# Multi-head attention added in parallel to a capacity-limited mixture of experts

A Trainium2 kernel in raw Bass, and a series of changes to it. Each change is traced through the code, then its result is given.

The kernel runs three blocks in turn: `project_and_route` normalises the tokens, projects q, k and v, computes the shared expert and scatters tokens into `xbuf`; `run_experts` works through 32 experts two at a time; `attend` runs 32 heads (two batches of 16) of 16 query tiles each. Inside a block every engine has its own instruction stream, and semaphore counts alone order the streams. In `attend` the tensor engine fills PSUM banks with scores, transposes, value products and output projections, the scalar engine takes exponentials and copies, and the vector engine adds each projected tile into `acc`. Meanwhile gpsimd gathers each token's expert rows into `rows`, adds them to the shared part and writes the result to `scr["rest"]`. After each batch's last head the sync engine loads `rest` tile by tile, the vector engine adds it to `acc`, and the tile is stored.

## The inputs

The reference program's inputs, by name, type and shape:

~~~text
L0_attn_x: float32 [2, 2048, 256]
L0_attn_W_Q: float32 [16, 64, 256]
L0_attn_b_Q: float32 [16, 64]
L0_attn_W_K: float32 [16, 64, 256]
L0_attn_b_K: float32 [16, 64]
L0_attn_W_V: float32 [16, 64, 256]
L0_attn_b_V: float32 [16, 64]
L0_attn_W_O: float32 [16, 256, 64]
L0_attn_b_O: float32 [256]
L0_ffn_router_weight: float32 [32, 256]
L0_ffn_e_score_correction_bias: float32 [32]
L0_ffn_gate_up_proj: float32 [32, 256, 256]
L0_ffn_down_proj: float32 [32, 256, 128]
L0_ffn_shared_gate: float32 [512, 256]
L0_ffn_shared_up: float32 [512, 256]
L0_ffn_shared_down: float32 [256, 512]
~~~

## The kernel

This version passes the check below. Parts that the changes do not touch are left out, as marked.

~~~python
from contextlib import ExitStack
import concourse.bass as bass
from concourse import mybir
F32 = mybir.dt.float32
F32R = mybir.dt.float32r
BF16 = mybir.dt.bfloat16
U32 = mybir.dt.uint32
ALU = mybir.AluOpType
ACT = mybir.ActivationFunctionType
AX = mybir.AxisListType
P = 128
B, T, D = 2, 2048, 256
TOK = B * T
NT = TOK // P
DK = D // P
H, DH = 16, 64
E, K = 32, 8
I, SI = 128, 512
CAP = 512
LIMIT, SCALE, EPS = 7.0, 2.5, 1e-5
CH = 512
NC = TOK // CH
TPC = CH // P
NS = T // P
SLOTS = E * CAP
def wait_pos(eng, sem, value):
    if not isinstance(value, int) or value > 0:
        eng.wait_ge(sem, value)
def wait_apart(eng, sem, value, passed):
    if isinstance(value, int):
        wait_pos(eng, sem, value)
    else:
        eng.wait_ge(sem, value)
        eng.sem_inc(passed, 1)
class Memory:
    def __init__(self, nc, stack, tag):
        self.nc, self.stack, self.tag = nc, stack, tag
    def sb(self, name, shape, dt=F32):
        return self.stack.enter_context(self.nc.sbuf_tensor(f"{self.tag}_{name}", shape, dt))
    def ps(self, name, shape, dt=F32):
        return self.stack.enter_context(self.nc.psum_tensor(f"{self.tag}_{name}", shape, dt))
    def sem(self, name):
        return self.stack.enter_context(self.nc.semaphore(f"{self.tag}_{name}"))
    def sems(self, name, n):
        return [self.sem(f"{name}{i}") for i in range(n)]
def project_and_route(nc, io, scr, keep):
    with ExitStack() as stack:
# ... lines 48 to 126 left out
        base_stored = m.sem("base_stored")
        sp_waits, pool_waits = m.sem("sp_waits"), m.sem("pool_waits")
        block = stack.enter_context(nc.Block())
        XG = NT // 4
        ZR = SLOTS // P // 4
        N_WEIGHTS = 12
        def qk_units(c):
            for u in range(H):
                yield c * H + u, u, u % 2, u // 2
        @block.sync
        def _(sp):
            for g in range(4):
                sp.dma_start(x_sb[:, g * XG:(g + 1) * XG, :],
                             io["x"][g * XG * P:(g + 1) * XG * P, :].rearrange("(t p) d -> p t d", p=P)
                             ).then_inc(x_loaded[g], 16)
            for dst, src in ((wr, io["wr"]), (wq, io["wq"]), (wk, io["wk"]), (wv, io["wv"]), (wg, io["wg"]),
                             (wu, io["wu"]), (wd, io["wd"])):
                sp.dma_start(dst[:, :, :], src).then_inc(weights_loaded, 16)
            sp.dma_start(bq[:, :], io["bq"]).then_inc(weights_loaded, 16)
            sp.dma_start(bk[:, :], io["bk"]).then_inc(weights_loaded, 16)
            sp.dma_start(bv[:, :], io["bv"].partition_broadcast(P)).then_inc(weights_loaded, 16)
            sp.dma_start(bo[:, :], io["bo"].partition_broadcast(P)).then_inc(weights_loaded, 16)
            sp.dma_start(eb[:, :], io["eb"].partition_broadcast(P)).then_inc(weights_loaded, 16)
            sp.wait_ge(zero_made, 1)
            for g in range(ZR):
                sp.dma_start(scr["xbuf"].rearrange("(g p r) d -> g p (r d)", p=P, r=4)[g], zeros[:, :]
                             ).then_inc(zero_stored, 16)
            sp.dma_start(scr["ye"][SLOTS:SLOTS + P, :], zeros[:, 0:D]).then_inc(zero_stored, 16)
            def store_qk(c):
                for n, u, is_key, pair in qk_units(c):
                    dst = scr["k" if is_key else "q"]
                    wait_apart(sp, qk_lo, n + 1, sp_waits)
                    for part, src in ((0, part_hi), (1, part_lo)):
                        sp.dma_start(dst[part, pair * P:(pair + 1) * P, bass.ds(c * CH, CH)],
                                     src[:, u % 4, :].bitcast(F32)).then_inc(qk_stored[u % 4], 16)
            with sp.Fori(0, NC) as c:
                store_qk(c)
            for t in range(NT):
                for half in range(2):
                    n = 2 * t + half
                    wait_apart(sp, v_lo, n + 1, sp_waits)
                    sp.dma_start(scr["v"][half * 8:half * 8 + 8, :, t, :].rearrange("h p c -> p h c"),
                                 v_parts[:, half, :, :, :].rearrange("p h a c -> p h (a c)").bitcast(F32)
                                 ).then_inc(v_stored[half], 16)
            with sp.Fori(0, NC) as c:
                wait_apart(sp, base_done, c + 1, sp_waits)
                sp.dma_start(scr["base"][:, bass.ds(c * TPC, TPC), :], base[:, :, :]).then_inc(base_stored, 16)
            for n in range(4):
                sp.wait_ge(qk_stored[n], NC * H // 4 * 32)
            for half in range(2):
                sp.wait_ge(v_stored[half], NT * 16)
            sp.wait_ge(base_stored, NC * 16)
            sp.wait_ge(zero_stored, (ZR + 1) * 16)
        @block.gpsimd
        def _(pool):
            ident, n = keep["ident"], 0
            nc.gpsimd.memset(ident[:, :], 0.0)
            nc.gpsimd.memset(earlier[:, :], 1.0)
            nc.gpsimd.memset(onesb[:, :], 1.0)
            nc.gpsimd.memset(minus_half[:, :], -0.5).then_inc(pool_step, 1)
            pool.wait_ge(pool_step, 1)
            nc.gpsimd.affine_select(out=ident[:, :], in_=ident[:, :], compare_op=ALU.not_equal, fill=1.0,
                                    base=0, pattern=[[-1, P]], channel_multiplier=1)
            nc.gpsimd.affine_select(out=earlier[:, :], in_=earlier[:, :], compare_op=ALU.is_gt, fill=0.0,
                                    base=0, pattern=[[1, P]], channel_multiplier=-1)
            nc.gpsimd.iota(ebase[:, :, :], pattern=[[0, NT], [CAP, E]], base=1, channel_multiplier=0,
                           allow_small_or_imprecise_dtypes=True).then_inc(consts_made, 1)
            for g in range(4):
                tiles = slice(g * XG, (g + 1) * XG)
                wait_apart(pool, moments_done, g + 1, pool_waits)
                nc.gpsimd.tensor_scalar(veps[:, tiles], moments[:, tiles, 1], EPS, None, ALU.add
                                        ).then_inc(pool_step, 1)
                wait_apart(pool, pool_step, g + 2, pool_waits)
                nc.gpsimd.tensor_tensor(rstd[:, tiles], veps[:, tiles], minus_half[:, tiles], ALU.pow
                                        ).then_inc(rstd_done, 1)
            pool.wait_ge(index_done, 1)
            pool.wait_ge(zero_stored, (ZR + 1) * 16)
            def scatter(i):
                for q in range(2):
                    wait_apart(pool, scattered[q], i * (K * 16), pool_waits)
                    nc.gpsimd.tensor_copy(stage_i[:, q, :], keep["index"][:, bass.ds(2 * i + q, 1), :]
                                          .rearrange("p a k -> p (a k)"))
                    nc.gpsimd.tensor_copy(stage_x[:, q, :], xn[:, bass.ds(2 * i + q, 1), :]
                                          .rearrange("p a d -> p (a d)")).then_inc(staged, 1)
                    wait_apart(pool, staged, 2 * i + q + 1, pool_waits)
                    for k in range(K):
                        nc.gpsimd.indirect_dma_start(
                            out=scr["xbuf"][:, :],
                            out_offset=bass.IndirectOffsetOnAxis(ap=stage_i[:, q, k:k + 1], axis=0),
                            in_=stage_x[:, q, :], in_offset=None,
                            bounds_check=SLOTS - 1, oob_is_err=False).then_inc(scattered[q], 16)
            scatter(0)
            with pool.Fori(1, NT // 2) as i:
                scatter(i)
            for q in range(2):
                pool.wait_ge(scattered[q], NT // 2 * K * 16)
        @block.scalar
        def _(act):
            for n in range(2 * NC):
                act.wait_ge(xt_ready, n + 1)
                nc.scalar.copy(xnT[:, n % 2, (n // 2) * CH:(n // 2 + 1) * CH], ps[:, n % 4, :]
                               ).then_inc(xnT_done, 1)
            for half in range(2):
                act.wait_ge(logits_done, half + 1)
                nc.scalar.activation(score[:, half * 16:half * 16 + 16, :],
                                     ps[:, 4 + half, :].rearrange("p (t e) -> p t e", e=E), ACT.Sigmoid
                                     ).then_inc(score_done, 1)
            def qk_high(c):
                for n, u, is_key, pair in qk_units(c):
                    bias = (bk if is_key else bq)[:, pair:pair + 1]
                    act.wait_ge(qk_ready, n + 1)
                    wait_pos(act, qk_stored[u % 4], (c * 4 + u // 4) * 32)
                    nc.scalar.activation(part_hi[:, u % 4, :], ps[:, 4 + u % 4, :], ACT.Identity, bias=bias
                                         ).then_inc(qk_hi, 1)
            qk_high(0)
            with act.Fori(1, NC) as c:
                qk_high(c)
            for n in range(2 * NT):
                act.wait_ge(v_summed, n + 1)
                wait_pos(act, v_stored[n % 2], (n // 2) * 16)
                nc.scalar.copy(v_parts[:, n % 2, :, 0, :],
                               v_sum[:, n % 2, :].rearrange("p (h c) -> p h c", c=DH)).then_inc(v_hi, 1)
            with act.Fori(0, NC) as c:
                for u in range(4):
                    act.wait_ge(gu_ready, c * 4 + u + 1)
                    nc.scalar.activation(silu_g[:, u % 2, :], ps[:, 2 * (u % 2), :], ACT.Silu
                                         ).then_inc(silu_done, 1)
        @block.vector
        def _(dve):
# ... lines 256 to 274 left out
            def link(ins):
                steps[0] += 1
                ins.then_inc(route_step, 1)
                dve.wait_ge(route_step, steps[0])
# ... lines 279 to 332 left out
            def qk_low(c):
                for n, u, is_key, pair in qk_units(c):
                    bias = (bk if is_key else bq)[:, pair:pair + 1]
                    dve.wait_ge(qk_hi, n + 1)
                    nc.vector.scalar_tensor_tensor(out=part_lo[:, u % 4, :], in0=ps[:, 4 + u % 4, :], scalar=bias,
                                                   in1=part_hi[:, u % 4, :].bitcast(F32), op0=ALU.add,
                                                   op1=ALU.subtract).then_inc(qk_lo, 1)
            with dve.Fori(0, NC) as c:
                qk_low(c)
            def v_low(n):
                dve.wait_ge(v_hi, n + 1)
                nc.vector.tensor_tensor(v_parts[:, n % 2, :, 1, :],
                                        v_sum[:, n % 2, :].rearrange("p (h c) -> p h c", c=DH),
                                        v_parts[:, n % 2, :, 0, :].bitcast(F32), ALU.subtract).then_inc(v_lo, 1)
            for n in range(2 * NT):
                dve.wait_ge(v_ready, n + 1)
                wait_pos(dve, v_lo, n - 1)
                nc.vector.tensor_tensor(v_sum[:, n % 2, :], ps[:, n % 4, :],
                                        bv[:, (n % 2) * 512:(n % 2 + 1) * 512], ALU.add).then_inc(v_summed, 1)
                if n:
                    v_low(n - 1)
            v_low(2 * NT - 1)
            def shared(c):
                for u in range(4):
                    dve.wait_ge(silu_done, c * 4 + u + 1)
                    if u == 0:
                        wait_pos(dve, down_ready, c)
                    nc.vector.tensor_tensor(hid[:, u, :], silu_g[:, u % 2, :], ps[:, 2 * (u % 2) + 1, :],
                                            ALU.mult).then_inc(hid_done, 1)
                dve.wait_ge(down_ready, c + 1)
                wait_pos(dve, base_stored, c * 16)
                for h in range(2):
                    last = nc.vector.tensor_tensor(base[:, 2 * h:2 * h + 2, :],
                                                   ps[:, 4 + h, :].rearrange("p (t d) -> p t d", d=D),
                                                   x_sb[:, bass.ds(c * TPC + 2 * h, 2), :], ALU.add)
                last.then_inc(base_done, 1)
# ... lines 369 to 372 left out
        def _(pe):
# ... lines 374 to 415 left out
            pe.wait_ge(counts_read, 1)
            for n in range(2 * NT):
                t, half = n // 2, n % 2
                wait_pos(pe, v_summed, n - 3)
                for k in range(DK):
                    last = nc.tensor.matmul(ps[:, n % 4, :], xnT[:, k, t * P:(t + 1) * P],
                                            wv[:, k, half * 512:(half + 1) * 512],
                                            start=(k == 0), stop=(k == DK - 1))
                last.then_inc(v_ready, 1)
            def shared(c):
                for u in range(4):
                    wait_pos(pe, hid_done, c * 4 + u - 1)
                    for bank, w in ((2 * (u % 2), wg), (2 * (u % 2) + 1, wu)):
                        for k in range(DK):
                            last = nc.tensor.matmul(ps[:, bank, :], w[:, k, u * P:(u + 1) * P],
                                                    xnT[:, k, bass.ds(c * CH, CH)],
                                                    start=(k == 0), stop=(k == DK - 1))
                    last.then_inc(gu_ready, 1)
                pe.wait_ge(hid_done, c * 4 + 4)
                wait_pos(pe, base_done, c)
                for j in range(TPC):
                    for u in range(4):
                        last = nc.tensor.matmul(ps[:, 4 + j // 2, (j % 2) * D:(j % 2 + 1) * D],
                                                hid[:, u, j * P:(j + 1) * P], wd[:, u, :],
                                                start=(u == 0), stop=(u == 3))
                last.then_inc(down_ready, 1)
            pe.wait_ge(v_summed, 2 * NT)
            pe.wait_ge(qk_lo, NC * H)
            shared(0)
            with pe.Fori(1, NC) as c:
                shared(c)
def run_experts(nc, io, scr, keep):
    with ExitStack() as stack:
        m = Memory(nc, stack, "ex")
        ps = m.ps("ps", [P, 8, CH])
        CT = CAP // P
        xe = m.sb("xe", [P, 2, CT, D])
        xeT = m.sb("xeT", [P, 2, DK, CAP])
        gu = m.sb("gu", [P, 2, DK, 2 * I])
        dn = m.sb("dn", [P, 2, D])
# ... lines 456 to 472 left out
        stored = m.sems("stored", 2)
        sp_waits, pool_waits = m.sem("sp_waits"), m.sem("pool_waits")
        block = stack.enter_context(nc.Block())
        @block.sync
        def _(sp):
            def load(i):
                for q in range(2):
                    e = 2 * i + q
                    wait_apart(sp, turned, 2 * i + q - 1, sp_waits)
                    wait_apart(sp, gu_ready, 2 * i + q - 1, sp_waits)
                    wait_apart(sp, dn_kept, 2 * i + q - 1, sp_waits)
                    sp.dma_start(xe[:, q, :, :], scr["xbuf"][bass.ds(e * CAP, CAP), :]
                                 .rearrange("(t p) d -> p t d", p=P)).then_inc(loaded[q], 16)
                    sp.dma_start(gu[:, q, :, :], io["gu"][bass.ds(e, 1), :, :, :]
                                 .rearrange("a p k o -> p (a k) o")).then_inc(loaded[q], 16)
                    sp.dma_start(dn[:, q, :], io["dn"][bass.ds(e, 1), :, :]
                                 .rearrange("a p d -> p (a d)")).then_inc(loaded[q], 16)
            load(0)
            with sp.Fori(1, E // 2) as i:
                load(i)
        @block.gpsimd
        def _(pool):
            def store(i):
                for q in range(2):
                    e = 2 * i + q
                    wait_apart(pool, ye_done, 2 * i + q + 1, pool_waits)
                    pool.dma_start(scr["ye"][bass.ds(e * CAP, CAP), :].rearrange("(t p) d -> p t d", p=P),
                                   ye[:, q, :, :]).then_inc(stored[q], 16)
            with pool.Fori(0, E // 2) as i:
                store(i)
            for q in range(2):
                pool.wait_ge(stored[q], E // 2 * 16)
        @block.scalar
        def _(act):
            def turn(i, q):
                n = 2 * i + q
                act.wait_ge(turned, n + 1)
                nc.scalar.copy(xeT[:, q, :, :], ps[:, 2 * q:2 * q + 2, :]).then_inc(xeT_done, 1)
            def down(i, q):
                n = 2 * i + q
                act.wait_ge(down_ready, n + 1)
                wait_pos(act, stored[q], i * 16)
                nc.scalar.copy(ye[:, q, :, :].rearrange("p t d -> p (t d)"),
                               ps[:, 2 * q:2 * q + 2, :].rearrange("p b c -> p (b c)")).then_inc(ye_done, 1)
            def silu(i, q):
                n = 2 * i + q
                act.wait_ge(gate_done, n + 1)
                nc.scalar.activation(silu_g[:, q, :], gate[:, q, :], ACT.Silu).then_inc(silu_done, 1)
            for q in range(2):
                turn(0, q)
                silu(0, q)
            def both(i):
                for q in range(2):
                    turn(i, q)
                    down(i - 1, q)
                    silu(i, q)
            both(1)
            with act.Fori(2, E // 2) as i:
                both(i)
            for q in range(2):
                down(E // 2 - 1, q)
        @block.vector
        def _(dve):
            def hidden(i):
                for q in range(2):
                    n = 2 * i + q
                    dve.wait_ge(gu_ready, n + 1)
                    wait_pos(dve, down_ready, n - 1)
                    nc.vector.tensor_copy(dn_old[:, q, :], dn[:, q, :]).then_inc(dn_kept, 1)
                    nc.vector.tensor_scalar(gate[:, q, :], ps[:, 4 + 2 * q, :], LIMIT, None, ALU.min
                                            ).then_inc(gate_done, 1)
                    nc.vector.tensor_scalar(up[:, q, :], ps[:, 5 + 2 * q, :], LIMIT, -LIMIT, ALU.min, ALU.max
                                            ).then_inc(up_done, 1)
                    dve.wait_ge(up_done, n + 1)
                    dve.wait_ge(silu_done, n + 1)
                    nc.vector.tensor_tensor(hid[:, q, :], silu_g[:, q, :], up[:, q, :], ALU.mult
                                            ).then_inc(hid_done, 1)
            hidden(0)
            with dve.Fori(1, E // 2) as i:
                hidden(i)
        @block.tensor
        def _(pe):
            def turn(i, q):
                pe.wait_ge(loaded[q], i * 48 + 48)
                wait_pos(pe, ye_done, 2 * i + q - 3)
                for k in range(DK):
                    for t in range(CT):
                        last = nc.tensor.transpose(ps[:, 2 * q + k, t * P:(t + 1) * P],
                                                   xe[:, q, t, k * P:(k + 1) * P], keep["ident"][:, :])
                last.then_inc(turned, 1)
            def gate_up(i, q):
                n = 2 * i + q
                pe.wait_ge(xeT_done, n + 1)
                wait_pos(pe, up_done, n - 1)
                for side in range(2):
                    for k in range(DK):
                        last = nc.tensor.matmul(ps[:, 4 + 2 * q + side, :], gu[:, q, k, side * I:(side + 1) * I],
                                                xeT[:, q, k, :], start=(k == 0), stop=(k == DK - 1))
                last.then_inc(gu_ready, 1)
            def down(i, q):
                n = 2 * i + q
                pe.wait_ge(hid_done, n + 1)
                pe.wait_ge(dn_kept, n + 1)
                for t in range(CT):
                    last = nc.tensor.matmul(ps[:, 2 * q + t // 2, (t % 2) * D:(t % 2 + 1) * D],
                                            hid[:, q, t * P:(t + 1) * P], dn_old[:, q, :], start=True, stop=True)
                last.then_inc(down_ready, 1)
            for q in range(2):
                turn(0, q)
                gate_up(0, q)
            def both(i):
                for q in range(2):
                    turn(i, q)
                    pe.wait_ge(xeT_done, 2 * i + q + 1)
                    down(i - 1, q)
                    gate_up(i, q)
            both(1)
            with pe.Fori(2, E // 2) as i:
                both(i)
            for q in range(2):
                down(E // 2 - 1, q)
GT = 4
TILES = T // P
GROUPS = TILES // GT
PV_LAG = GT + 1
OUT_LAG = 2 * GT + 1
LAST = OUT_LAG + TILES
BANK = (4, 5, 7, 7)
FREED = (4, 4, 3, 1)
OUT_BANK = 4
BACK = (1, 1, 1, 2)
def attend(nc, io, scr, keep):
    with ExitStack() as stack:
# ... lines 606 to 617 left out
        half_max = m.sb("half_max", [P, 2, 2])
        neg_max = m.sb("neg_max", [P, 2])
        half_sum = m.sb("half_sum", [P, TILES, 2])
        total = m.sb("total", [P, TILES])
        inv = m.sb("inv", [P, TILES])
        g_index = m.sb("g_index", [P, K], U32)
        g_gain = m.sb("g_gain", [P, K])
        rows = m.sb("rows", [P, 4, D])
        rest = m.sb("rest", [P, D])
        rest_t = m.sb("rest_t", [P, D])
        q_loaded = m.sems("q_loaded", 2)
        k_loaded = m.sems("k_loaded", 2)
        v_loaded = m.sems("v_loaded", GT)
        wo_loaded = m.sems("wo_loaded", 2)
        scored = m.sem("scored")
        max_step = m.sem("max_step")
        max_done = m.sem("max_done")
        exp_done = m.sem("exp_done")
        turned = m.sem("turned")
        high_done = m.sem("high_done")
        low_done = m.sem("low_done")
        pv_done = m.sem("pv_done")
        oT_done = m.sem("oT_done")
        sum_step = m.sem("sum_step")
        inv_done = m.sem("inv_done")
        projected = m.sem("projected")
        cleared = m.sem("cleared")
        added = m.sem("added")
        rest_loaded = m.sem("rest_loaded")
        finished = m.sem("finished")
        stored = m.sem("stored")
        g_staged = m.sem("g_staged")
        g_base = m.sem("g_base")
        gathered = m.sem("gathered")
        g_step = m.sem("g_step")
        g_stored = m.sem("g_stored")
        sp_waits, pool_waits = m.sem("sp_waits"), m.sem("pool_waits")
        block = stack.enter_context(nc.Block())
        def slots(b, h):
            head = b * H + h
            whole = isinstance(h, int)
            for s in range(LAST if whole and h == H - 1 else TILES):
                tile = head * TILES + s
                back = [(s - 1) // GT, (s - PV_LAG) // GT, (s - OUT_LAG) // GT]
                turn = not (whole and h == 0) or s >= 1
                late = not (whole and h == 0) or s >= 2
                pv = not (whole and h == 0) or s >= PV_LAG
                out = not (whole and h == 0) or s >= OUT_LAG
                yield dict(
                    s=s, head=head, tile=tile, scores=s < TILES, turn=turn and s <= TILES,
                    late=late and s <= TILES + 1,
                    pv=(head * GROUPS + back[1], back[1] % 2, (s - PV_LAG) % GT)
                    if pv and s < PV_LAG + TILES else None,
                    out=(head * GROUPS + back[2], back[2] % GROUPS, (s - OUT_LAG) % GT, s < OUT_LAG)
                    if out and s < OUT_LAG + TILES else None)
        def over_heads(eng, body):
            for b in range(B):
                for s in slots(b, 0):
                    body(b, 0, s)
                with eng.Fori(1, H - 1) as h:
                    for s in slots(b, h):
                        body(b, h, s)
                for s in slots(b, H - 1):
                    body(b, H - 1, s)
        @block.sync
        def _(sp):
            def load_q(b, h, g):
                group = (b * H + h) * GROUPS + g
                wait_apart(sp, scored, 2 * GT * (group - 1), sp_waits)
                for part, dst in ((0, q_hh), (1, q_ll)):
                    src = scr["q"][part, bass.ds(h * DH, DH), b * T + g * CH:b * T + (g + 1) * CH]
                    for rows_ in (slice(0, DH), slice(DH, P)):
                        sp.dma_start(dst[rows_, g % 2, :].bitcast(F32), src).then_inc(q_loaded[g % 2], 16)
            def load_k(b, h, side):
                head = b * H + h
                wait_apart(sp, scored, 2 * ((head - 1) * TILES + (side + 1) * TILES // 2), sp_waits)
                for part in range(2):
                    sp.dma_start(k_hl[part * DH:(part + 1) * DH, side, :].bitcast(F32),
                                 scr["k"][part, bass.ds(h * DH, DH), b * T:(b + 1) * T]).then_inc(k_loaded[side], 16)
            def load_v(b, h, quarter):
                wait_apart(sp, pv_done, GT * ((b * H + h) * GROUPS - 1) + quarter + 1, sp_waits)
                tiles = slice(quarter * GT, (quarter + 1) * GT)
                sp.dma_start(v_hl[:, tiles, :].bitcast(F32),
                             scr["v"][bass.ds(h, 1), :, b * NS + quarter * GT:b * NS + (quarter + 1) * GT, :]
                             .rearrange("a p t c -> p (a t) c")).then_inc(v_loaded[quarter], 16)
            def load_wo(b, h, side):
                wait_apart(sp, projected, (b * H + h) * TILES - TILES // 2 * (1 - side), sp_waits)
                sp.dma_start(wo[:, side, :], io["wo"][bass.ds(h, 1), :, :].rearrange("a p d -> p (a d)")
                             ).then_inc(wo_loaded[side], 16)
            def head_loads(b, h, following):
                load_q(b, h, 1)
                load_k(b, h, 1)
                load_wo(b, h, 0)
                for quarter in range(GT):
                    load_v(b, h, quarter)
                load_q(b, h, 2)
                load_q(b, h, 3)
                load_wo(b, h, 1)
                if following is not None:
                    load_k(*following, 0)
                    load_q(*following, 0)
            def finish_batch(b):
                for t in range(TILES):
                    n = b * TILES + t
                    wait_apart(sp, finished, n, sp_waits)
                    wait_apart(sp, g_stored, 16 * (n + 1), sp_waits)
                    sp.dma_start(rest_t[:, :], scr["rest"][:, n, :]).then_inc(rest_loaded, 16)
                    wait_apart(sp, finished, n + 1, sp_waits)
                    sp.dma_start(io["out"][n * P:(n + 1) * P, :], acc[:, t, :]).then_inc(stored, 16)
            load_k(0, 0, 0)
            load_q(0, 0, 0)
            for b in range(B):
                head_loads(b, 0, (b, 1))
                with sp.Fori(1, H - 1) as h:
                    head_loads(b, h, (b, h + 1))
                head_loads(b, H - 1, (b + 1, 0) if b + 1 < B else None)
                finish_batch(b)
            sp.wait_ge(stored, B * TILES * 16)
        @block.gpsimd
        def _(pool):
            def gather(n, k):
                nc.gpsimd.indirect_dma_start(
                    out=rows[:, k % 4, :], out_offset=None, in_=scr["ye"][:, :],
                    in_offset=bass.IndirectOffsetOnAxis(ap=g_index[:, k:k + 1], axis=0),
                    bounds_check=SLOTS, oob_is_err=True).then_inc(gathered, 16)
            with pool.Fori(0, NT) as n:
                nc.gpsimd.tensor_copy(g_index[:, :], keep["index"][:, bass.ds(n, 1), :]
                                      .rearrange("p a k -> p (a k)"))
                nc.gpsimd.tensor_copy(g_gain[:, :], keep["gain"][:, bass.ds(n, 1), :]
                                      .rearrange("p a k -> p (a k)")).then_inc(g_staged, 1)
                pool.dma_start(rest[:, :], scr["base"][:, bass.ds(n, 1), :].rearrange("p a d -> p (a d)")
                               ).then_inc(g_base, 16)
                wait_apart(pool, g_staged, n + 1, pool_waits)
                for r in range(2):
                    for k in range(4 * r, 4 * r + 4):
                        gather(n, k)
                    if r == 0:
                        wait_apart(pool, g_base, n * 16 + 16, pool_waits)
                    wait_apart(pool, gathered, n * (K * 16) + (r + 1) * 64, pool_waits)
                    for k in range(4):
                        nc.gpsimd.tensor_scalar(rows[:, k, :], rows[:, k, :], g_gain[:, 4 * r + k:4 * r + k + 1],
                                                None, ALU.mult).then_inc(g_step, 1)
                        wait_apart(pool, g_step, n * (2 * K) + 8 * r + 2 * k + 1, pool_waits)
                        nc.gpsimd.tensor_tensor(rest[:, :], rest[:, :], rows[:, k, :], ALU.add).then_inc(g_step, 1)
                        wait_apart(pool, g_step, n * (2 * K) + 8 * r + 2 * k + 2, pool_waits)
                pool.dma_start(scr["rest"][:, bass.ds(n, 1), :].rearrange("p a d -> p (a d)"), rest[:, :]
                               ).then_inc(g_stored, 16)
                wait_apart(pool, g_stored, n * 16 + 16, pool_waits)
        @block.tensor
        def _(pe):
            def transpose(s, unit):
                n = (s["tile"] - BACK[unit]) * GT + unit
                if unit % 2 == 0:
                    pe.wait_ge(exp_done, 2 * s["tile"] - 1 + unit // 2)
                wait_pos(pe, low_done, n + 1 - FREED[unit])
                if BANK[unit] == OUT_BANK and s["out"]:
                    wait_pos(pe, added, s["out"][0] * GT + s["out"][2])
                for j in range(GT):
                    t = unit * GT + j
                    last = nc.tensor.transpose(ps[:, BANK[unit], j * P:(j + 1) * P],
                                               prob[:, (s["s"] - BACK[unit]) % 2, t * P:(t + 1) * P], keep["ident"][:, :])
                last.then_inc(turned, 1)
            def score(s, half):
                i, head = s["s"], s["head"]
                g, j, side = i // GT, i % GT, i // (TILES // 2)
                if half == 0 and j == 0:
                    pe.wait_ge(q_loaded[g % 2], 64 * (head * 2 + g // 2) + 64)
                if half == 0 and i % (TILES // 2) == 0:
                    pe.wait_ge(k_loaded[side], 32 * head + 32)
                wait_pos(pe, exp_done, 2 * s["tile"] - 1 + half)
                for c in (2 * half, 2 * half + 1):
# ... lines 789 to 792 left out
                last.then_inc(scored, 1)
            def times_v(s, first, last_):
                group, parity, quarter = s["pv"]
                if first == 0:
# ... lines 797 to 808 left out
            def project(s):
                group, g, j, behind = s["out"]
                n = group * GT + j
                if j == 0:
                    pe.wait_ge(oT_done, group + 1)
                    pe.wait_ge(wo_loaded[g // 2], 16 * (s["head"] + (0 if behind else 1)))
                wait_pos(pe, added, n)
                if s["turn"]:
                    pe.wait_ge(low_done, (s["tile"] - 1) * GT + 1)
                nc.tensor.matmul(ps[:, OUT_BANK, 0:D], oT[:, g % 2, j * P:(j + 1) * P], wo[:, g // 2, :],
                                 start=True, stop=True).then_inc(projected, 1)
            def body(b, h, s):
                if s["scores"]:
                    score(s, 0)
                if s["late"]:
                    transpose(s, 3)
                if s["turn"]:
                    transpose(s, 0)
                if s["scores"]:
                    score(s, 1)
                if s["turn"]:
                    transpose(s, 1)
                    transpose(s, 2)
                if s["pv"]:
                    times_v(s, 0, GT)
                if s["out"]:
                    project(s)
            over_heads(pe, body)
        @block.scalar
        def _(act):
            def high(s, unit):
                i = s["s"] - BACK[unit]
                n = (s["tile"] - BACK[unit]) * GT + unit
                act.wait_ge(turned, n + 1)
                nc.scalar.copy(pT_hi[:, i // GT % 2, unit * GT:(unit + 1) * GT, i % GT * P:(i % GT + 1) * P],
                               ps[:, BANK[unit], :].rearrange("p (t c) -> p t c", c=P)).then_inc(high_done, 1)
            def exponent(s, half):
                i, tile = s["s"], s["tile"]
                if half == 0:
                    act.wait_ge(max_done, tile + 1)
                wait_pos(act, turned, GT * (tile - 2) + 2 * half + 2)
                nc.scalar.activation(prob[:, i % 2, half * 1024:(half + 1) * 1024],
                                     ps[:, 2 * half:2 * half + 2, :].rearrange("p b c -> p (b c)"),
                                     ACT.Exp, bias=neg_max[:, i % 2:i % 2 + 1], scale=DH ** -0.5,
                                     accum_out=half_sum[:, i % TILES, half:half + 1]).then_inc(exp_done, 1)
            def body(b, h, s):
                if s["late"]:
                    high(s, 3)
                if s["turn"]:
                    for unit in range(3):
                        high(s, unit)
                if s["scores"]:
                    exponent(s, 0)
                    exponent(s, 1)
                if s["pv"] and s["pv"][2] == GT - 1:
                    group, parity, _ = s["pv"]
                    act.wait_ge(pv_done, GT * (group + 1))
                    wait_pos(act, projected, GT * (group - 1))
                    nc.scalar.copy(oT[:, parity, :], ps[:, 6, :]).then_inc(oT_done, 1)
            over_heads(act, body)
        @block.vector
        def _(dve):
# ... lines 871 to 877 left out
            def maximum(s, half):
                i, tile = s["s"], s["tile"]
                dve.wait_ge(scored, 2 * tile + half + 1)
                nc.vector.tensor_reduce(half_max[:, i % 2, half:half + 1], ps[:, 2 * half:2 * half + 2, :],
                                        AX.XY, ALU.max).then_inc(max_step, 1)
                if half == 1:
                    dve.wait_ge(max_step, 2 * tile + 2)
                    wait_pos(dve, exp_done, 2 * (tile - 1))
                    nc.vector.tensor_scalar(neg_max[:, i % 2:i % 2 + 1], half_max[:, i % 2, 0:1],
                                            half_max[:, i % 2, 1:2], -(DH ** -0.5), ALU.max, ALU.mult
                                            ).then_inc(max_done, 1)
            def body(b, h, s):
                i, tile, head = s["s"], s["tile"], s["head"]
                first = isinstance(h, int) and h == 0
                if first and i == 0:
                    wait_pos(dve, stored, 16 * b * TILES)
                    nc.vector.memset(acc[:, :, :], 0.0).then_inc(cleared, 1)
                if s["scores"]:
                    maximum(s, 0)
                if s["late"]:
                    low(s, 3)
                if s["scores"]:
                    maximum(s, 1)
                if s["turn"]:
                    for unit in range(3):
                        low(s, unit)
                if s["out"]:
                    group, g, j, behind = s["out"]
                    n, t = group * GT + j, g * GT + j
                    dve.wait_ge(projected, n + 1)
                    if j == 0:
                        dve.wait_ge(inv_done, group + 1)
                    if first and i == OUT_LAG:
                        dve.wait_ge(cleared, b + 1)
                    wait_pos(dve, added, n - TILES // 2 + 1)
                    nc.vector.scalar_tensor_tensor(out=acc[:, t, :], in0=ps[:, OUT_BANK, 0:D], scalar=inv[:, t:t + 1],
                                                   in1=acc[:, t, :], op0=ALU.mult, op1=ALU.add
                                                   ).then_inc(added, 1)
                if s["pv"] and s["pv"][2] == 0:
                    group = s["pv"][0]
                    g = (s["s"] - PV_LAG) // GT % GROUPS
                    tiles = slice(g * GT, (g + 1) * GT)
                    dve.wait_ge(exp_done, 2 * GT * (group + 1))
                    nc.vector.tensor_tensor(total[:, tiles], half_sum[:, tiles, 0], half_sum[:, tiles, 1], ALU.add
                                            ).then_inc(sum_step, 1)
                    dve.wait_ge(sum_step, group + 1)
                    nc.vector.reciprocal(inv[:, tiles], total[:, tiles]).then_inc(inv_done, 1)
                if isinstance(h, int) and h == H - 1 and i == LAST - 1:
                    dve.wait_ge(added, (b + 1) * H * TILES)
                    for t in range(TILES):
                        n = b * TILES + t
                        dve.wait_ge(rest_loaded, 16 * (n + 1))
                        nc.vector.tensor_tensor(acc[:, t, :], acc[:, t, :], rest_t[:, :], ALU.add
                                                ).then_inc(finished, 1)
            over_heads(dve, body)
def build(nc, io):
    scr = {
        "xbuf": nc.dram_tensor("xbuf", (SLOTS, D), F32, kind="Internal").ap(),
        "ye": nc.dram_tensor("ye", (SLOTS + P, D), F32, kind="Internal").ap(),
        "q": nc.dram_tensor("q_parts", (2, H * DH, TOK), F32, kind="Internal").ap(),
        "k": nc.dram_tensor("k_parts", (2, H * DH, TOK), F32, kind="Internal").ap(),
        "v": nc.dram_tensor("v_parts", (H, P, NT, P), F32, kind="Internal").ap(),
        "base": nc.dram_tensor("base", (P, NT, D), F32, kind="Internal").ap(),
        "rest": nc.dram_tensor("rest", (P, NT, D), F32, kind="Internal").ap(),
    }
    with ExitStack() as stack:
        m = Memory(nc, stack, "keep")
        keep = {
            "ident": m.sb("ident", [P, P]),
            "index": m.sb("index", [P, NT, K], U32),
            "gain": m.sb("gain", [P, NT, K]),
        }
        project_and_route(nc, io, scr, keep)
        run_experts(nc, io, scr, keep)
        attend(nc, io, scr, keep)
def kernel(**inputs):
# ... lines 954 to 957 left out
    def halves(w):
        return w.T.reshape(DK, P, -1).transpose(1, 0, 2)
# ... lines 960 to 981 left out
    for name, v in laid.items():
        v = np.ascontiguousarray(v)
        arrays[f"in_{name}"] = v
        io[name] = nc.dram_tensor(f"in_{name}", v.shape, mybir.dt.from_np(v.dtype), kind="ExternalInput").ap()
    io["out"] = nc.dram_tensor("out", (TOK, D), F32, kind="ExternalOutput").ap()
# ... lines 987 to 990 left out
~~~

## The check

Each version is built for the chip and then run in the instruction-level simulator with its race detector on. The run must end, and the outputs must be finite and agree with the reference within bounds. A version can fail by a data race (a PSUM bank conflict among them), a semaphore race, a deadlock, NaN or inf, wrong values, a read of memory that it has not written, or a refusal by the build. The simulator fills memory that was never written with NaN and refuses most reads of bytes that still belong to an earlier tile.

## Change 1, to the kernel above

~~~diff
--- before.py
+++ after.py
@@ -624,7 +624,7 @@
         g_gain = m.sb("g_gain", [P, K])
         rows = m.sb("rows", [P, 4, D])
         rest = m.sb("rest", [P, D])
-        rest_t = m.sb("rest_t", [P, D])
+        rest_t = rows[:, 0:2, :]
         q_loaded = m.sems("q_loaded", 2)
         k_loaded = m.sems("k_loaded", 2)
         v_loaded = m.sems("v_loaded", GT)
@@ -643,9 +643,11 @@
         projected = m.sem("projected")
         cleared = m.sem("cleared")
         added = m.sem("added")
-        rest_loaded = m.sem("rest_loaded")
+        rest_loaded = m.sems("rest_loaded", 2)
         finished = m.sem("finished")
         stored = m.sem("stored")
+        restarted = m.sem("restarted")
+        out_stored = m.sem("out_stored")
         g_staged = m.sem("g_staged")
         g_base = m.sem("g_base")
         gathered = m.sem("gathered")
@@ -655,14 +657,14 @@
         block = stack.enter_context(nc.Block())
         def slots(b, h):
             head = b * H + h
-            whole = isinstance(h, int)
-            for s in range(LAST if whole and h == H - 1 else TILES):
+            opens = b == 0 and isinstance(h, int) and h == 0
+            for s in range(LAST if b == B - 1 and isinstance(h, int) and h == H - 1 else TILES):
                 tile = head * TILES + s
                 back = [(s - 1) // GT, (s - PV_LAG) // GT, (s - OUT_LAG) // GT]
-                turn = not (whole and h == 0) or s >= 1
-                late = not (whole and h == 0) or s >= 2
-                pv = not (whole and h == 0) or s >= PV_LAG
-                out = not (whole and h == 0) or s >= OUT_LAG
+                turn = not opens or s >= 1
+                late = not opens or s >= 2
+                pv = not opens or s >= PV_LAG
+                out = not opens or s >= OUT_LAG
                 yield dict(
                     s=s, head=head, tile=tile, scores=s < TILES, turn=turn and s <= TILES,
                     late=late and s <= TILES + 1,
@@ -716,14 +718,6 @@
                 if following is not None:
                     load_k(*following, 0)
                     load_q(*following, 0)
-            def finish_batch(b):
-                for t in range(TILES):
-                    n = b * TILES + t
-                    wait_apart(sp, finished, n, sp_waits)
-                    wait_apart(sp, g_stored, 16 * (n + 1), sp_waits)
-                    sp.dma_start(rest_t[:, :], scr["rest"][:, n, :]).then_inc(rest_loaded, 16)
-                    wait_apart(sp, finished, n + 1, sp_waits)
-                    sp.dma_start(io["out"][n * P:(n + 1) * P, :], acc[:, t, :]).then_inc(stored, 16)
             load_k(0, 0, 0)
             load_q(0, 0, 0)
             for b in range(B):
@@ -731,8 +725,11 @@
                 with sp.Fori(1, H - 1) as h:
                     head_loads(b, h, (b, h + 1))
                 head_loads(b, H - 1, (b + 1, 0) if b + 1 < B else None)
-                finish_batch(b)
-            sp.wait_ge(stored, B * TILES * 16)
+            for t in range(TILES):
+                sp.wait_ge(added, (B * H - 1) * TILES + t + 1)
+                sp.dma_start(io["out"][(NT - TILES + t) * P:(NT - TILES + t + 1) * P, :], acc[:, t, :]
+                             ).then_inc(out_stored, 16)
+            sp.wait_ge(out_stored, TILES * 16)
         @block.gpsimd
         def _(pool):
             def gather(n, k):
@@ -763,6 +760,15 @@
                 pool.dma_start(scr["rest"][:, bass.ds(n, 1), :].rearrange("p a d -> p (a d)"), rest[:, :]
                                ).then_inc(g_stored, 16)
                 wait_apart(pool, g_stored, n * 16 + 16, pool_waits)
+            for t in range(2):
+                pool.dma_start(rest_t[:, t, :], scr["rest"][:, t, :]).then_inc(rest_loaded[t], 16)
+            for t in range(TILES):
+                pool.wait_ge(finished, t + 1)
+                pool.dma_start(io["out"][t * P:(t + 1) * P, :], acc[:, t, :]).then_inc(stored, 16)
+                if t + 2 < TILES:
+                    pool.dma_start(rest_t[:, t % 2, :], scr["rest"][:, t + 2, :]).then_inc(rest_loaded[t % 2], 16)
+                pool.wait_ge(stored, 16 * (t + 1))
+                pool.dma_start(acc[:, t, :], scr["rest"][:, TILES + t, :]).then_inc(restarted, 16)
         @block.tensor
         def _(pe):
             def transpose(s, unit):
@@ -889,8 +895,7 @@
             def body(b, h, s):
                 i, tile, head = s["s"], s["tile"], s["head"]
                 first = isinstance(h, int) and h == 0
-                if first and i == 0:
-                    wait_pos(dve, stored, 16 * b * TILES)
+                if first and b == 0 and i == 0:
                     nc.vector.memset(acc[:, :, :], 0.0).then_inc(cleared, 1)
                 if s["scores"]:
                     maximum(s, 0)
@@ -913,6 +918,11 @@
                     nc.vector.scalar_tensor_tensor(out=acc[:, t, :], in0=ps[:, OUT_BANK, 0:D], scalar=inv[:, t:t + 1],
                                                    in1=acc[:, t, :], op0=ALU.mult, op1=ALU.add
                                                    ).then_inc(added, 1)
+                    if isinstance(head, int) and (head - behind + 1) == H:
+                        dve.wait_ge(rest_loaded[t % 2], 16 * (t // 2 + 1))
+                        dve.wait_ge(added, n + 1)
+                        nc.vector.tensor_tensor(acc[:, t, :], acc[:, t, :], rest_t[:, t % 2, :], ALU.add
+                                                ).then_inc(finished, 1)
                 if s["pv"] and s["pv"][2] == 0:
                     group = s["pv"][0]
                     g = (s["s"] - PV_LAG) // GT % GROUPS
@@ -922,13 +932,6 @@
                                             ).then_inc(sum_step, 1)
                     dve.wait_ge(sum_step, group + 1)
                     nc.vector.reciprocal(inv[:, tiles], total[:, tiles]).then_inc(inv_done, 1)
-                if isinstance(h, int) and h == H - 1 and i == LAST - 1:
-                    dve.wait_ge(added, (b + 1) * H * TILES)
-                    for t in range(TILES):
-                        n = b * TILES + t
-                        dve.wait_ge(rest_loaded, 16 * (n + 1))
-                        nc.vector.tensor_tensor(acc[:, t, :], acc[:, t, :], rest_t[:, :], ALU.add
-                                                ).then_inc(finished, 1)
             over_heads(dve, body)
 def build(nc, io):
     scr = {
~~~

The change runs the second batch's slots straight on from the first's, adds `rest` to `acc` as each tile ends, and has gpsimd store the first batch and reload `acc`. Two things are to be checked: whether each second-batch add into `acc[:, t, :]` is ordered after its `restarted` load, and whether `cleared` reaches every count the vector engine waits for.

In the vector engine's `body` the second batch's `scalar_tensor_tensor` into `acc[:, t, :]` stands behind waits on `projected`, `inv_done`, `cleared` and `added`. gpsimd's `pool.dma_start(acc[:, t, :], scr["rest"][:, TILES + t, :])` increments `restarted`, which is none of these. Tile 15's `finished` add, in slot 8, waits for `rest_loaded[1]` at 128, a load issued behind the `acc` loads of tiles 0 to 12, and so covers those. For tiles 13 to 15 load and add are unordered, but this fault needs the add to issue.

`cleared` is incremented by the memset, now under `if first and b == 0 and i == 0:`, so its final count is 1. The line `dve.wait_ge(cleared, b + 1)` is kept under `if first and i == OUT_LAG:`. For b = 1, h = 0 it asks for 2 in slot 9, in front of the first second-batch add: head 16, group 64, n = 256.

The vector engine stops there with `added` at 256, so no unordered add is reached. The tensor engine cannot pass slot 10, where `transpose(s, 0)`, whose bank is `OUT_BANK`, waits for `added` at 64 * 4 + 1. Sync's `load_q` for head 17 waits for scores the tensor engine no longer issues. Only the vector engine could move `cleared`, and it is the one waiting: a deadlock.

Verdict: it deadlocks.

Result: the version deadlocked.

~~~text
DeadlockException: Deadlock detected!
simulate(): machine quiescent with 32 timeline(s) still parked — deadlock:
  core 0 I-12088: parked on SemWait { wait: SyncWait { sync_type: semaphore, id: 184, ant_name: Some("at_cleared"), wait_mode: sem_ge_imm, wait_value: Some(2), wait_reg: None }, receive_overhead_ns: 11 }
  core 0 I-13281: parked on SemWait { wait: SyncWait { sync_type: semaphore, id: 96, ant_name: Some("barrier_Pool_Activation_PE_DVE_SP_gather"), wait_mode: sem_ge_imm, wait_value: Some(4), wait_reg: None }, receive_overhead_ns: 8 }
  core 0 I-3058: parked on SemWait { wait: SyncWait { sync_type: semaphore, id: 172, ant_name: Some("at_scored"), wait_mode: sem_ge_imm, wait_value: Some(536), wait_reg: None }, receive_overhead_ns: 0 }
[cut]
~~~

## Change 2, to the kernel above

~~~diff
--- before.py
+++ after.py
@@ -624,7 +624,7 @@
         g_gain = m.sb("g_gain", [P, K])
         rows = m.sb("rows", [P, 4, D])
         rest = m.sb("rest", [P, D])
-        rest_t = m.sb("rest_t", [P, D])
+        rest_t = rows[:, 0:2, :]
         q_loaded = m.sems("q_loaded", 2)
         k_loaded = m.sems("k_loaded", 2)
         v_loaded = m.sems("v_loaded", GT)
@@ -643,9 +643,11 @@
         projected = m.sem("projected")
         cleared = m.sem("cleared")
         added = m.sem("added")
-        rest_loaded = m.sem("rest_loaded")
+        rest_loaded = m.sems("rest_loaded", 2)
         finished = m.sem("finished")
         stored = m.sem("stored")
+        restarted = m.sem("restarted")
+        out_stored = m.sem("out_stored")
         g_staged = m.sem("g_staged")
         g_base = m.sem("g_base")
         gathered = m.sem("gathered")
@@ -655,14 +657,14 @@
         block = stack.enter_context(nc.Block())
         def slots(b, h):
             head = b * H + h
-            whole = isinstance(h, int)
-            for s in range(LAST if whole and h == H - 1 else TILES):
+            opens = b == 0 and isinstance(h, int) and h == 0
+            for s in range(LAST if b == B - 1 and isinstance(h, int) and h == H - 1 else TILES):
                 tile = head * TILES + s
                 back = [(s - 1) // GT, (s - PV_LAG) // GT, (s - OUT_LAG) // GT]
-                turn = not (whole and h == 0) or s >= 1
-                late = not (whole and h == 0) or s >= 2
-                pv = not (whole and h == 0) or s >= PV_LAG
-                out = not (whole and h == 0) or s >= OUT_LAG
+                turn = not opens or s >= 1
+                late = not opens or s >= 2
+                pv = not opens or s >= PV_LAG
+                out = not opens or s >= OUT_LAG
                 yield dict(
                     s=s, head=head, tile=tile, scores=s < TILES, turn=turn and s <= TILES,
                     late=late and s <= TILES + 1,
@@ -716,14 +718,6 @@
                 if following is not None:
                     load_k(*following, 0)
                     load_q(*following, 0)
-            def finish_batch(b):
-                for t in range(TILES):
-                    n = b * TILES + t
-                    wait_apart(sp, finished, n, sp_waits)
-                    wait_apart(sp, g_stored, 16 * (n + 1), sp_waits)
-                    sp.dma_start(rest_t[:, :], scr["rest"][:, n, :]).then_inc(rest_loaded, 16)
-                    wait_apart(sp, finished, n + 1, sp_waits)
-                    sp.dma_start(io["out"][n * P:(n + 1) * P, :], acc[:, t, :]).then_inc(stored, 16)
             load_k(0, 0, 0)
             load_q(0, 0, 0)
             for b in range(B):
@@ -731,8 +725,11 @@
                 with sp.Fori(1, H - 1) as h:
                     head_loads(b, h, (b, h + 1))
                 head_loads(b, H - 1, (b + 1, 0) if b + 1 < B else None)
-                finish_batch(b)
-            sp.wait_ge(stored, B * TILES * 16)
+            for t in range(TILES):
+                sp.wait_ge(added, (B * H - 1) * TILES + t + 1)
+                sp.dma_start(io["out"][(NT - TILES + t) * P:(NT - TILES + t + 1) * P, :], acc[:, t, :]
+                             ).then_inc(out_stored, 16)
+            sp.wait_ge(out_stored, TILES * 16)
         @block.gpsimd
         def _(pool):
             def gather(n, k):
@@ -763,6 +760,15 @@
                 pool.dma_start(scr["rest"][:, bass.ds(n, 1), :].rearrange("p a d -> p (a d)"), rest[:, :]
                                ).then_inc(g_stored, 16)
                 wait_apart(pool, g_stored, n * 16 + 16, pool_waits)
+            for t in range(2):
+                pool.dma_start(rest_t[:, t, :], scr["rest"][:, t, :]).then_inc(rest_loaded[t], 16)
+            for t in range(TILES):
+                pool.wait_ge(finished, t + 1)
+                pool.dma_start(io["out"][t * P:(t + 1) * P, :], acc[:, t, :]).then_inc(stored, 16)
+                if t + 2 < TILES:
+                    pool.dma_start(rest_t[:, t % 2, :], scr["rest"][:, t + 2, :]).then_inc(rest_loaded[t % 2], 16)
+                pool.wait_ge(stored, 16 * (t + 1))
+                pool.dma_start(acc[:, t, :], scr["rest"][:, TILES + t, :]).then_inc(restarted, 16)
         @block.tensor
         def _(pe):
             def transpose(s, unit):
@@ -889,8 +895,7 @@
             def body(b, h, s):
                 i, tile, head = s["s"], s["tile"], s["head"]
                 first = isinstance(h, int) and h == 0
-                if first and i == 0:
-                    wait_pos(dve, stored, 16 * b * TILES)
+                if first and b == 0 and i == 0:
                     nc.vector.memset(acc[:, :, :], 0.0).then_inc(cleared, 1)
                 if s["scores"]:
                     maximum(s, 0)
@@ -907,12 +912,19 @@
                     dve.wait_ge(projected, n + 1)
                     if j == 0:
                         dve.wait_ge(inv_done, group + 1)
-                    if first and i == OUT_LAG:
-                        dve.wait_ge(cleared, b + 1)
+                    if first and b == 0 and i == OUT_LAG:
+                        dve.wait_ge(cleared, 1)
+                    if first and b == 1 and i >= OUT_LAG:
+                        dve.wait_ge(restarted, 16 * (t + 1 if i < TILES - 1 else TILES))
                     wait_pos(dve, added, n - TILES // 2 + 1)
                     nc.vector.scalar_tensor_tensor(out=acc[:, t, :], in0=ps[:, OUT_BANK, 0:D], scalar=inv[:, t:t + 1],
                                                    in1=acc[:, t, :], op0=ALU.mult, op1=ALU.add
                                                    ).then_inc(added, 1)
+                    if isinstance(head, int) and (head - behind + 1) == H:
+                        dve.wait_ge(rest_loaded[t % 2], 16 * (t // 2 + 1))
+                        dve.wait_ge(added, n + 1)
+                        nc.vector.tensor_tensor(acc[:, t, :], acc[:, t, :], rest_t[:, t % 2, :], ALU.add
+                                                ).then_inc(finished, 1)
                 if s["pv"] and s["pv"][2] == 0:
                     group = s["pv"][0]
                     g = (s["s"] - PV_LAG) // GT % GROUPS
@@ -922,13 +934,6 @@
                                             ).then_inc(sum_step, 1)
                     dve.wait_ge(sum_step, group + 1)
                     nc.vector.reciprocal(inv[:, tiles], total[:, tiles]).then_inc(inv_done, 1)
-                if isinstance(h, int) and h == H - 1 and i == LAST - 1:
-                    dve.wait_ge(added, (b + 1) * H * TILES)
-                    for t in range(TILES):
-                        n = b * TILES + t
-                        dve.wait_ge(rest_loaded, 16 * (n + 1))
-                        nc.vector.tensor_tensor(acc[:, t, :], acc[:, t, :], rest_t[:, :], ALU.add
-                                                ).then_inc(finished, 1)
             over_heads(dve, body)
 def build(nc, io):
     scr = {
~~~

The change joins the two batches' slots, moves the first batch's final add and store into the stream, reloads `acc` from `scr["rest"]`, and makes `rest_t` a view of `rows`. Two things are to be checked: whether the `restarted` waits order all sixteen `acc` tiles before their second-batch adds, and whether gpsimd has finished with `rows` before `rest_t` is loaded.

Head 16's slots 9 to 15 add tiles 0 to 6. In front of them `dve.wait_ge(restarted, 16 * (t + 1 if i < TILES - 1 else TILES))` asks for 16 up to 96, and for 256 in slot 15. gpsimd issues load t + 1 of `acc` only once store t + 1, issued behind load t, has brought `stored` to 16 * (t + 2). The Trainium skill's page "DMA: Bandwidth & Descriptors" states that all 16 engines of a gpsimd DMA post an increment, each landing after that engine's earlier writes. So 16 * (t + 1) means tiles 0 to t are in. Tiles 7 to 15 are first added in head 17's slots 0 to 8, behind the wait for 256. The sixteenth `finished` add stands in head 16's slot 8, so every wait can be met.

`rest_t` is `rows[:, 0:2, :]`. Every `tensor_tensor` reading `rows` is followed by a wait on `g_step`; the last (n = 31, r = 1, k = 3) asks for 496 + 8 + 6 + 2 = 512, all increments. The first `rest_t` loads stand after it. Load t + 2 reuses a half only after `finished` reaches t + 1.

Verdict: it passes the check.

Result: the version passed the check.

## Change 3, on top of change 2

~~~diff
--- before.py
+++ after.py
@@ -915,7 +915,7 @@
                     if first and b == 0 and i == OUT_LAG:
                         dve.wait_ge(cleared, 1)
                     if first and b == 1 and i >= OUT_LAG:
-                        dve.wait_ge(restarted, 16 * (t + 1 if i < TILES - 1 else TILES))
+                        dve.wait_ge(restarted, 16 * (t + 1))
                     wait_pos(dve, added, n - TILES // 2 + 1)
                     nc.vector.scalar_tensor_tensor(out=acc[:, t, :], in0=ps[:, OUT_BANK, 0:D], scalar=inv[:, t:t + 1],
                                                    in1=acc[:, t, :], op0=ALU.mult, op1=ALU.add
~~~

In the second batch's first head, the vector engine's wait on `restarted` becomes `16 * (t + 1)` at every slot, where the last slot had asked for `16 * TILES`. Two things are to be checked: whether a count of `16 * (t + 1)` means `acc[:, t, :]` has landed, and whether tiles of `acc` first added in the next head are ordered after their loads.

In iteration t gpsimd stores `acc[:, t, :]`, waits for `stored` at 16 * (t + 1), then reloads the tile and increments `restarted`. Store t + 1 is issued behind load t and must complete before load t + 1. By the Trainium skill's page "DMA: Bandwidth & Descriptors" each of a gpsimd DMA's sixteen increments lands after that engine's earlier writes. A count of 16 * (t + 1) therefore means tiles 0 to t have landed.

The waits stand in head 16's slots 9 to 15, where t is 0 to 6, so the largest asks for 112. Tiles 7 to 15 are added in head 17's slots 0 to 8, where `h` is a loop variable and `first` is false. The add there waits on `projected`, `inv_done` and `added`, which the tensor and vector engines increment.

One earlier wait reaches further: tile 15's `finished` add waits for `rest_loaded[1]` at 128. That load is issued in iteration 13, behind the `acc` loads of tiles 0 to 12, and covers them. It is issued before iteration 13's own reload. In head 17's slot 6 the vector engine reads `acc[:, 13, :]` with nothing ordering it after that reload: a data race.

Verdict: it fails with a data race.

Result: the version failed with a data race.

~~~text
RaceCondition: Single-core race (core 0)
READ(at_acc) without proper synchronization with prior op WRITE(at_acc) that updates at_restarted to 224, but this READ only waited on at_restarted >= 208. The prior op is SDMA packets on SWDGE queue 0 (qPoolDynamic) engines 0,1,2,3,4,5,6,7,8,9,10,11,12,13,14,15 (#651 on engine 0).
Prior Instruction I-3524 :  PL DMACopy wait:S[at_stored]>=224 out=[dt.float32@at_acc_set+3328:[[4096, 128], [1, 256]]] in=[dt.float32@rest_set+7424:[[8192, 128], [1, 256]]] queue=qPoolDynamic mode=Copy oob_is_err=True cce_op=AluOpType.bypass single_packet=False ant_dge_precooked=False  update:S[at_restarted]+=16
[cut]
~~~

## Change 4, to the kernel above

~~~diff
--- before.py
+++ after.py
@@ -554,10 +554,10 @@
         def _(pe):
             def turn(i, q):
                 pe.wait_ge(loaded[q], i * 48 + 48)
-                wait_pos(pe, ye_done, 2 * i + q - 3)
+                wait_pos(pe, xeT_done, 2 * i + q)
                 for k in range(DK):
                     for t in range(CT):
-                        last = nc.tensor.transpose(ps[:, 2 * q + k, t * P:(t + 1) * P],
+                        last = nc.tensor.transpose(ps[:, k, t * P:(t + 1) * P],
                                                    xe[:, q, t, k * P:(k + 1) * P], keep["ident"][:, :])
                 last.then_inc(turned, 1)
             def gate_up(i, q):
@@ -573,8 +573,9 @@
                 n = 2 * i + q
                 pe.wait_ge(hid_done, n + 1)
                 pe.wait_ge(dn_kept, n + 1)
+                wait_pos(pe, ye_done, n)
                 for t in range(CT):
-                    last = nc.tensor.matmul(ps[:, 2 * q + t // 2, (t % 2) * D:(t % 2 + 1) * D],
+                    last = nc.tensor.matmul(ps[:, 2 + t // 2, (t % 2) * D:(t % 2 + 1) * D],
                                             hid[:, q, t * P:(t + 1) * P], dn_old[:, q, :], start=True, stop=True)
                 last.then_inc(down_ready, 1)
             for q in range(2):
@@ -583,7 +584,6 @@
             def both(i):
                 for q in range(2):
                     turn(i, q)
-                    pe.wait_ge(xeT_done, 2 * i + q + 1)
                     down(i - 1, q)
                     gate_up(i, q)
             both(1)
~~~

In `run_experts` the tensor engine's `turn` now always writes banks 0 and 1 and its `down` banks 2 and 3, with new waits on `xeT_done` and `ye_done`. Two things are to be checked: whether those waits order each bank's overwrite after its previous copy, and whether the scalar engine's `turn` and `down` read the banks written for both values of `q`.

`wait_pos(pe, xeT_done, 2 * i + q)` lets turn n write banks 0 and 1 after n `turn` copies, and `wait_pos(pe, ye_done, n)` lets down n write banks 2 and 3 after n `down` copies. Each count covers the previous use of its banks only if the copies read those same banks.

The scalar engine's copies both still read `ps[:, 2 * q:2 * q + 2, :]`. For `turn(0, 1)` that is banks 2 and 3, while the transposes that raised `turned` to 2 wrote banks 0 and 1. The tensor engine first writes banks 2 and 3 in `down(0, 0)` of `both(1)`. It gets there after `gate_up(0, 1)`, which waits for `xeT_done` at 2, the increment of that very copy. So the copy always comes first.

`ps` spans eight banks, the whole of PSUM, so the copy reads bytes that still belong to `project_and_route`, whose gate and up matmuls wrote banks 2 and 3. The read is refused; a chip would carry stale sums into `xeT`. A second fault, `down(0, 0)` copying banks 0 and 1 instead of 2 and 3, stands later in the scalar stream.

Verdict: it reads memory that it has not written, or goes out of bounds.

Result: the version read memory that it had not written, or went out of bounds.

~~~text
RuntimeError: Attempt to read data for psum tensor ex_ps (id: 2) accessed memory that's potentially conflicting with
  - pr_ps (line 41, 
~~~

## Change 5, to the kernel above

~~~diff
--- before.py
+++ after.py
@@ -422,15 +422,19 @@
                                             wv[:, k, half * 512:(half + 1) * 512],
                                             start=(k == 0), stop=(k == DK - 1))
                 last.then_inc(v_ready, 1)
-            def shared(c):
-                for u in range(4):
-                    wait_pos(pe, hid_done, c * 4 + u - 1)
-                    for bank, w in ((2 * (u % 2), wg), (2 * (u % 2) + 1, wu)):
-                        for k in range(DK):
-                            last = nc.tensor.matmul(ps[:, bank, :], w[:, k, u * P:(u + 1) * P],
-                                                    xnT[:, k, bass.ds(c * CH, CH)],
-                                                    start=(k == 0), stop=(k == DK - 1))
-                    last.then_inc(gu_ready, 1)
+            def gate_up(c, u):
+                wait_pos(pe, hid_done, c * 4 + u - 1)
+                for bank, w in ((2 * (u % 2), wg), (2 * (u % 2) + 1, wu)):
+                    for k in range(DK):
+                        last = nc.tensor.matmul(ps[:, bank, :], w[:, k, u * P:(u + 1) * P],
+                                                xnT[:, k, bass.ds(c * CH, CH)],
+                                                start=(k == 0), stop=(k == DK - 1))
+                last.then_inc(gu_ready, 1)
+            def shared(c, following):
+                for u in range(1, 4):
+                    gate_up(c, u)
+                if following:
+                    gate_up(c + 1, 0)
                 pe.wait_ge(hid_done, c * 4 + 4)
                 wait_pos(pe, base_done, c)
                 for j in range(TPC):
@@ -441,9 +445,11 @@
                 last.then_inc(down_ready, 1)
             pe.wait_ge(v_summed, 2 * NT)
             pe.wait_ge(qk_lo, NC * H)
-            shared(0)
-            with pe.Fori(1, NC) as c:
-                shared(c)
+            gate_up(0, 0)
+            shared(0, True)
+            with pe.Fori(1, NC - 1) as c:
+                shared(c, True)
+            shared(NC - 1, False)
 def run_experts(nc, io, scr, keep):
     with ExitStack() as stack:
         m = Memory(nc, stack, "ex")
@@ -507,13 +513,13 @@
             def turn(i, q):
                 n = 2 * i + q
                 act.wait_ge(turned, n + 1)
-                nc.scalar.copy(xeT[:, q, :, :], ps[:, 2 * q:2 * q + 2, :]).then_inc(xeT_done, 1)
+                nc.scalar.copy(xeT[:, q, :, :], ps[:, 0:2, :]).then_inc(xeT_done, 1)
             def down(i, q):
                 n = 2 * i + q
                 act.wait_ge(down_ready, n + 1)
                 wait_pos(act, stored[q], i * 16)
                 nc.scalar.copy(ye[:, q, :, :].rearrange("p t d -> p (t d)"),
-                               ps[:, 2 * q:2 * q + 2, :].rearrange("p b c -> p (b c)")).then_inc(ye_done, 1)
+                               ps[:, 2:4, :].rearrange("p b c -> p (b c)")).then_inc(ye_done, 1)
             def silu(i, q):
                 n = 2 * i + q
                 act.wait_ge(gate_done, n + 1)
~~~

The change issues the next chunk's first `gate_up` before the current chunk's down matmuls, and fixes the `ps` banks the scalar engine copies in `run_experts`. Two things are to be checked: whether the scalar `turn` and `down` read the banks the tensor engine fills for each `q`, and whether `hid_done` protects banks 0 and 1 from the early `gate_up(c + 1, 0)`.

The tensor engine still writes `ps[:, 2 * q + k, ...]` in `turn` and `ps[:, 2 * q + t // 2, ...]` in `down`. The scalar engine now copies `ps[:, 0:2, :]` and `ps[:, 2:4, :]` for both q. So `turn(0, 1)` copies expert 0's transposes, and `down(0, 0)` copies banks 2 and 3 while its products lie in 0 and 1. Those wrong values would show only in the outputs.

Ordering breaks sooner. In `both(1)` the tensor engine runs `turn(1, 0)`, `down(0, 0)`, `gate_up(1, 0)`, `turn(1, 1)`. `down_ready` at 1 releases the scalar copy of banks 2 and 3. `turn(1, 1)` writes those banks, and its `wait_pos(pe, ye_done, 2 * i + q - 3)` has value 0, so it waits for nothing. The last scalar count awaited, `xeT_done` at 3, precedes that copy in the scalar stream. The Trainium skill's page "PSUM — Partial Sum Buffer" makes two engines on one bank and quadrant a collision.

`gate_up(c + 1, 0)` waits for `hid_done` at 4c + 3. That is u = 2, the last reader of banks 0 and 1, whose vector read follows its `silu_done`. This place holds; the copy in `run_experts` races.

Verdict: it fails with a data race.

Result: the version failed with a data race.

~~~text
PsumBankConflict: PSUM bank conflict (core 0): PE WRITE(ex_ps) and the earlier Activation READ(ex_ps) both use PSUM bank 2, partitions 0-31, and nothing orders them: the earlier instruction is Activation instruction #248 and engine PE is only synchronized with Activation instructions through #247. Two engines may not access one 2048-byte PSUM bank within the same 32-partition quadrant at the same time, reads included and whether or not their bytes overlap (here partitions 0-127 on Activation and 0-127 on PE): the bank is one single-ported RAM per partition and the hardware does not arbitrate. On trn2 the NEFF runs to completion and NRT reports TRAINIUM_NC_ERROR_TYPE_PSUM_COLLISION (NRT_EXEC_COMPLETED_WITH_ERR, code 1004), a colliding read can return corrupted data and a colliding Activation or DVE write is mostly dropped; measured for every pairing of a PE write, an Activation read or write and a DVE read or write in one block, clean across quadrants and across banks. Order the two with a semaphore wait, or put them on different banks. (neuron-cc's scheduler fences such pairs, in a pass concourse does not run; Tile serializes the accesses to each PSUM bank.)
[cut]
~~~
